# A change to a kernel

A Trainium2 kernel in raw Bass. Each change is traced through the code before it is run; then its result is given, and at the end why.

## The inputs

The reference program's inputs, by name, type and shape:

~~~text
L0_attn_x: float32 [1, 1024, 512]
L0_attn_Wq: float32 [4096, 512]
L0_attn_Wk: float32 [1024, 512]
L0_attn_Wv: float32 [1024, 512]
L0_attn_Wo: float32 [512, 4096]
L0_attn_q_norm_w: float32 [128]
L0_attn_k_norm_w: float32 [128]
L0_ffn_gate_w: int32 [512, 1792]
L0_ffn_gate_z: int32 [4, 1792]
L0_ffn_gate_s: float32 [4, 1792]
L0_ffn_up_w: int32 [512, 1792]
L0_ffn_up_z: int32 [4, 1792]
L0_ffn_up_s: float32 [4, 1792]
L0_ffn_down_w: int32 [1792, 512]
L0_ffn_down_z: int32 [14, 512]
L0_ffn_down_s: float32 [14, 512]
~~~

## The kernel

This version passes the check below. Parts that the changes do not touch are left out, as marked.

~~~python
from contextlib import ExitStack
import numpy as np
import concourse.bass as bass
from concourse import mybir
F32 = mybir.dt.float32
F32R = mybir.dt.float32r
I32 = mybir.dt.int32
ALU = mybir.AluOpType
ACT = mybir.ActivationFunctionType
P = 128
TOK, DM = 1024, 512
HEADS, GROUPS, HD = 32, 8, 128
PER = HEADS // GROUPS
HID = 1792
QT = TOK // P
KT = DM // P
IT = HID // P
CH = 512
# ... lines 19 to 55 left out
def group_order(first, last):
    out = []
    for j in range(PER):
# ... lines 59 to 62 left out
        if first:
            out += ["kv0"] * (j == 0) + [f"qc1_{nx}"] + [f"w2_{j}"] * w + FIRST_KV[j][j == 0:]
        else:
            out += [f"qc1_{nx}"] * more + [f"w2_{j}"] * w + [f"kv{j}"] * (not last)
# ... lines 67 to 72 left out
class Places:
    def __init__(self, kind, g=None):
        self.order = {"pro": PRO, "first": FIRST, "steady": STEADY, "last": LAST, "epi": EPI}[kind]
        hi = lambda names: sum(map(split_by_act, names))
        a, b = len(PRO), hi(PRO)
        if kind == "pro":
# ... lines 79 to 83 left out
        a, b = a + len(FIRST), b + hi(FIRST)
        self.parity = a % 2
        if kind == "epi":
            self.a, self.b = a + len(STEADY) * (GROUPS - 2) + len(LAST), b + hi(STEADY) * (GROUPS - 2) + hi(LAST)
            self.parity = self.a % 2
            return
        n, m = len(STEADY), hi(STEADY)
        self.a, self.b = g * n + (a - n), g * m + (b - m)
    def n(self, name, more=1):
        return self.a + (self.order.index(name) + more)
    def hi(self, name):
        i = self.order.index(name)
        return self.b + sum(map(split_by_act, self.order[:i + 1]))
    def bank(self, name):
        return (self.parity + self.order.index(name)) % 2
assert len(STEADY) % 2 == 0
def f(ap):
    return ap.bitcast(F32)
# ... lines 102 to 105 left out
def attention(nc, stack, keep, block, x, wq, wkv, wo, slopes, qkw, mats, down_sc):
    sb = lambda n, shape, dt=F32: stack.enter_context(nc.sbuf_tensor(n, shape, dt))
    sem = lambda n: keep["stack"].enter_context(nc.semaphore(n))
    xh, xl, s_acc = keep["xh"], keep["xl"], keep["s"]
    xs = s_acc[:, :].rearrange("p (i n) -> p i n", i=QT)
    sT = s_acc[:, :].rearrange("p (m n) -> p m n", m=KT)
    pt_h, pt_l = sb("pt_h", [P, PT_COLS], F32R), sb("pt_l", [P, PT_COLS], F32R)
    oT_h, oT_l = sb("oT_h", [P, PER, TOK], F32R), sb("oT_l", [P, PER, TOK], F32R)
    kT_h, kT_l = sb("kT_h", [P, TOK], F32R), sb("kT_l", [P, TOK], F32R)
    v_h, v_l = sb("v_h", [P, QT, HD], F32R), sb("v_l", [P, QT, HD], F32R)
    q_h, q_l = sb("q_h", [P, TOK], F32R), sb("q_l", [P, TOK], F32R)
    wq_h, wq_l = sb("wq_h", [P, KT, HD], F32R), sb("wq_l", [P, KT, HD], F32R)
    wkv_h, wkv_l = (keep[n][:, :].rearrange("p (k w) -> p k w", w=2 * HD) for n in ("w0_h", "w0_l"))
    wo_h, wo_l = sb("wo_h", [P, PER, DM], F32R), sb("wo_l", [P, PER, DM], F32R)
    wq_in, wo_in = sb("wq_in", [P, KT, HD]), sb("wo_in", [P, DM])
    kv = keep["stage"][:, 0:QT * 2 * HD].rearrange("p (k w) -> p k w", w=2 * HD)
    wkv_in = keep["stage"][:, QT * 2 * HD:].rearrange("p (k w) -> p k w", w=2 * HD)
    sq = sb("sq", [P, TOK])
    pb = sb("pb", [P, PBUF_COLS])
    rel = sb("rel", [P, TOK])
    junk = sb("junk", [P, HD])
    ident = sb("ident", [P, P])
    sl = sb("sl", [P, HEADS])
    qk_w = sb("qk_w", [P, 2])
    qk = sb("qk", [P, 1])
    cst = sb("cst", [P, 3])
    stats = sb("stats", [P, QT, 6])
    mv = sb("mv", [P, QT, 2])
    var_e = sb("var_e", [P, QT])
    rstd = sb("rstd", [P, QT])
    shift = sb("shift", [P, QT])
    kss, kms, kinv = sb("kss", [P, QT]), sb("kms", [P, QT]), sb("kinv", [P, QT])
    ssum = sb("ssum", [P, QT])
    ms, root, inv, ninv, coef = (sb(n, [P, QT]) for n in ("ms", "root", "inv", "ninv", "coef"))
    low, rsum, rinv = sb("low", [P, QT]), sb("rsum", [P, QT]), sb("rinv", [P, QT])
    S, T, O = keep["S"], keep["T"], keep["O"]
    XN_DVE, XN_ACT = (0, 1, 2, 4, 6), (3, 5, 7)
    LN_BANKS = [T[0][:, :], T[1][:, :]] + [S[n // 2][:, n % 2 * CH:(n % 2 + 1) * CH] for n in range(4)]
    x_in = [sem(f"x_in{i}") for i in range(QT)]
    tab_in = sem("tab_in")
    wq_ld, wkv_ld, wo_ld = sem("wq_ld"), sem("wkv_ld"), sem("wo_ld")
    wq_split, wkv_split, wo_split = sem("wq_split"), sem("wkv_split"), sem("wo_split")
# ... lines 148 to 150 left out
    warm, qk_ready = sem("warm"), sem("qk_ready")
    tr_ready, tr_hi, tr_lo = sem("tr_ready"), sem("tr_hi"), sem("tr_lo")
    out_ready, out_hi, out_free = keep["out_ready"], sem("out_hi"), keep["out_free"]
    kss_ready, kms_ready, kinv_ready, kn_ready, v_ready = (
        sem("kss_ready"), sem("kms_ready"), sem("kinv_ready"), sem("kn_ready"), sem("v_ready"))
    kt_ready, kt_hi, kt_lo = sem("kt_ready"), sem("kt_hi"), sem("kt_lo")
    ms_ready = sem("ms_ready")
    root_ready, coef_ready = sem("root_ready"), sem("coef_ready")
    bias_ready, scores_ready, logits_ready = sem("bias_ready"), sem("scores_ready"), sem("logits_ready")
    exps_ready, rinv_ready, probs_ready = sem("exps_ready"), sem("rinv_ready"), sem("probs_ready")
    wq_hi, wkv_hi, wo_hi, v_hi_done = sem("wq_hi"), sem("wkv_hi"), sem("wo_hi"), sem("v_hi_done")
    SETUP = 6
    ffn_in, ffn_f = staging(keep["stage"])
    slot = {"gate": slice(0, CH), "up": slice(CH, 2 * CH)}
    ffn_ld, ffn_diff, ffn_scaled, ffn_hi, ffn_ready = (
        {k: keep[f"{k}_{n}"] for k in ffn_in} for n in ("ld", "diff", "scaled", "w_hi", "w_ready"))
    def pbuf(idx, t):
        a, w = PBUF[idx % 4]
        return pb[:, a:a + (t + 1) * P]
    def pt_lot(pt, t, n):
        k0, m = parts(t)[n]
        c, ql = t // CT, t % CT
        if k0 == 0 and c == 1:
            return pt[:, 0:4 * CH].rearrange("p (k w) -> p k w", w=CH)[:, :, ql * P:(ql + 1) * P]
        a = DIAG[c] + ql * P
        return pt[:, a:a + m * STEP].rearrange("p (k w) -> p k w", w=STEP)[:, :, 0:P]
# ... lines 177 to 183 stand in the diff
        sp.dma_start(sl[:, :], slopes).then_inc(tab_in, 16)
        sp.dma_start(qk_w[:, :], qkw).then_inc(tab_in, 16)
        sp.dma_start(wo_in[:, :], wo[0]).then_inc(wo_ld, 16)
        sp.dma_start(keep["dsc"][:, :, :], down_sc).then_inc(keep["dsc_in"], 16)
        def group(g, last=False):
            for j in range(PER):
                h = g * PER + j
                if last and j == 1:
                    sp.wait_ge(v_ready, GROUPS)
                    sp.wait_ge(wkv_split, GROUPS + 1)
                    ffn_load(0)
                if j == 0 and not last:
                    sp.wait_ge(wkv_split, g + 2)
                    sp.dma_start(wkv_in[:, :, :], wkv[g + 1]).then_inc(wkv_ld, 16)
# ... lines 198 to 216 left out
    def _(pool):
# ... lines 218 to 222 left out
        g_.iota(rel[:, :], pattern=[[1, TOK]], base=-(TOK - P), channel_multiplier=-1,
# ... lines 224 to 227 left out
        g_.affine_select(out=rel[:, :], in_=rel[:, :], compare_op=ALU.is_ge, fill=MASKED, base=TOK - P,
                         pattern=[[-1, TOK]], channel_multiplier=1).then_inc(setup, 1)
        for c in range(NC):
            a, _, _ = pt_range(c, CT * c + 3)
            for pt in (pt_h, pt_l):
                g_.memset(f(pt[:, a:a + P]), 0.0).then_inc(setup, 1)
        def lo_part(lo, src, hi, hi_done, done, n):
            pool.wait_ge(hi_done, n + 1)
            g_.tensor_tensor(lo, src, f(hi), ALU.subtract).then_inc(done, 1)
        def wq_lo(h):
# ... lines 238 to 245 stand in the diff
            cs = slice(c * CT, (c + 1) * CT)
            n = h * 2 + (1 - c)
            pool.wait_ge(ms_ready, n + 1)
            half = lambda k: cst[:, k:k + 1].to_broadcast([P, CT])
            g_.tensor_tensor(inv[:, cs], ms[:, cs], half(0), ALU.pow).then_inc(root_ready, 1)
            pool.wait_ge(root_ready, n * 2 + 1)
            g_.tensor_tensor(root[:, cs], ms[:, cs], inv[:, cs], ALU.mult).then_inc(root_ready, 1)
            g_.tensor_tensor(ninv[:, cs], inv[:, cs], half(2), ALU.mult).then_inc(coef_ready, 1)
            pool.wait_ge(root_ready, n * 2 + 2)
            slope = sl[:, bass.ds(h, 1)] if not isinstance(h, int) else sl[:, h:h + 1]
            g_.tensor_tensor(coef[:, cs], root[:, cs], slope.to_broadcast([P, CT]),
                             ALU.mult).then_inc(coef_ready, 1)
        def bias(h, idx):
# ... lines 259 to 269 left out
            g_.tensor_tensor(pbuf(idx, t), rel[:, TOK - w:TOK], coef[:, t:t + 1].to_broadcast([P, w]),
                             ALU.mult).then_inc(bias_ready, 1)
        def k_inv(g, c):
            cs = slice(c * CT, (c + 1) * CT)
# ... lines 274 to 276 left out
        def k_norm(g, c):
            cs = slice(c * CT, (c + 1) * CT)
            k_inv(g, c)
            pool.wait_ge(kinv_ready, NC * g + c + 1)
            g_.tensor_tensor(kv[:, cs, 0:HD], kv[:, cs, 0:HD],
                             kinv[:, cs].rearrange("p (k o) -> p k o", o=1).to_broadcast([P, CT, HD]),
                             ALU.mult).then_inc(kn_ready, 1)
        def ln_rows(n):
            ts = slice(2 * n, 2 * n + 2)
            pool.wait_ge(ln_var, n + 1)
            g_.tensor_tensor(rstd[:, ts], var_e[:, ts], cst[:, 0:1].to_broadcast([P, 2]), ALU.pow).then_inc(ln_rstd, 1)
            pool.wait_ge(ln_rstd, n + 1)
            if n > 0:
                i = 2 * n + 1
                g_.tensor_scalar(shift[:, i:i + 1], mv[:, i, 0:1], rstd[:, i:i + 1], -1.0, ALU.mult,
# ... lines 292 to 304 stand in the diff
        bias(0, 1)
        def group(g, kind):
            at = Places(kind, g)
            last = kind == "last"
            for j in range(PER):
                h = g * PER + j
                more = not (last and j == PER - 1)
                bias(h, 2)
                bias(h, 3)
                if j == 0 and not last and kind != "first":
                    wkv_lo(g + 1)
# ... lines 316 to 319 left out
                if j == 0:
                    lo_part(v_l[:, :, :], kv[:, :, HD:2 * HD], v_h[:, :, :], v_hi_done, v_ready, g)
# ... lines 322 to 326 left out
                if last and j == 2:
                    for k in ffn_in:
                        pool.wait_ge(ffn_diff[k], 1)
                        g_.tensor_tensor(ffn_f[k], ffn_f[k], ffn_in[k][2], ALU.mult).then_inc(ffn_scaled[k], 1)
                if last and j == 3:
                    for k in ffn_in:
                        pool.wait_ge(ffn_hi[k], 1)
                        g_.tensor_tensor(keep["w0_l"][:, slot[k]], ffn_f[k], f(keep["w0_h"][:, slot[k]]),
                                         ALU.subtract).then_inc(ffn_ready[k], 1)
# ... lines 336 to 347 left out
    def _(act):
        a_ = nc.scalar
        def lot(h, t, n):
            m = parts(t)[n][1]
            act.wait_ge(tr_ready, part_no(h, (t, n)) + 1)
            bank = T[place_in_head(h, (t, n)) % 2]
            a_.activation(pt_lot(pt_h, t, n), bank[:, 0:m * P].rearrange("p (k w) -> p k w", w=P),
                          ACT.Copy).then_inc(tr_hi, 1)
# ... lines 356 to 358 left out
        def exp(h, idx):
            t = TILES[idx]
            act.wait_ge(logits_ready, h * QT + (idx + 1))
            a_.activation(pbuf(idx, t), pbuf(idx, t), ACT.Exp, bias=low[:, idx:idx + 1], scale=-1.0,
                          accum_out=rsum[:, idx:idx + 1]).then_inc(exps_ready, 1)
        def q_hi(at, name):
            cs = slice(CH * (name[2] == "1"), CH * (name[2] == "1") + CH)
            act.wait_ge(out_ready, at.n(name))
            a_.activation(q_h[:, cs], O[at.bank(name)][:, :], ACT.Copy)
            a_.activation(sq[:, cs], O[at.bank(name)][:, :], ACT.Square).then_inc(out_hi, 1)
        def v_hi(at, name, j):
            cs = slice(CH * (name[1] == "1"), CH * (name[1] == "1") + CH)
            act.wait_ge(out_ready, at.n(name))
            a_.activation(oT_h[:, j, cs], O[at.bank(name)][:, :], ACT.Copy).then_inc(out_hi, 1)
        def k_squares(at, names, g):
            for name in names:
                act.wait_ge(out_free, at.n(name))
                for k in (2 * int(name[2]), 2 * int(name[2]) + 1):
                    if not (isinstance(g, int) and g * QT + k == 0):
                        act.wait_ge(kss_ready, g * QT + k)
                    a_.activation(junk[:, :], kv[:, k, 0:HD], ACT.Square,
                                  accum_out=kss[:, k:k + 1]).then_inc(kss_ready, 1)
        def wq_hi_part(h):
            act.wait_ge(wq_ld, h * 16 + 16)
            a_.activation(wq_h[:, :, :], wq_in[:, :, :], ACT.Copy).then_inc(wq_hi, 1)
        def wkv_hi_part(g):
            act.wait_ge(wkv_ld, g * 16 + 16)
            a_.activation(wkv_h[:, :, :], wkv_in[:, :, :], ACT.Copy).then_inc(wkv_hi, 1)
        def kT_hi_part(g, cs):
            a_.activation(kT_h[:, cs], S[0][:, cs], ACT.Copy, scale=qk[:, 0:1]).then_inc(kt_hi, 1)
        def wo_hi_part(h, j):
            act.wait_ge(wo_ld, h * 16 + 16)
            a_.activation(wo_h[:, j, :], wo_in[:, :], ACT.Copy).then_inc(wo_hi, 1)
        pro = Places("pro")
        def ln_hi(tiles):
            for i in tiles:
                act.wait_ge(tr_ready, i + 1)
                a_.activation(xh[:, :, i * P:(i + 1) * P], LN_BANKS[i % 6].rearrange("p (k w) -> p k w", w=P),
                              ACT.Copy).then_inc(tr_hi, 1)
        def ln_rows(i):
# ... lines 399 to 423 stand in the diff
            if kind != "first":
                act.wait_ge(kt_ready, g + 2)
                kT_hi_part(g, slice(0, TOK))
            for j in range(PER):
                h = g * PER + j
                more = not (kind == "last" and j == PER - 1)
                prev = not (kind == "first" and j == 0)
                if prev:
                    lots(h - 1, 1)
# ... lines 433 to 435 left out
                elif kind == "steady":
                    wkv_hi_part(g + 1)
                if kind == "first" and j == 0:
                    act.wait_ge(kt_ready, 2)
                    kT_hi_part(0, slice(CH, TOK))
# ... lines 441 to 452 left out
                if j == 0:
                    a_.activation(v_h[:, :, :], kv[:, :, HD:2 * HD], ACT.Copy).then_inc(v_hi_done, 1)
# ... lines 455 to 463 left out
                if kind == "first":
                    k_squares(at, FIRST_KV[j][:2 - j], 1)
                elif kind != "last":
                    k_squares(at, [f"kv{j}"], g + 1)
# ... lines 468 to 470 left out
                if kind == "first" and j == 1:
                    k_squares(at, ["kv3"], 1)
                v_hi(at, f"v1_{j}", j)
                exp(h, 7)
                if kind == "last" and j == 2:
                    for k in ffn_in:
                        act.wait_ge(ffn_scaled[k], 1)
                        a_.activation(keep["w0_h"][:, slot[k]], ffn_f[k], ACT.Copy).then_inc(ffn_hi[k], 1)
# ... lines 479 to 486 left out
    def _(dve):
        v_ = nc.vector
        def ln_stats(tiles):
            for i in tiles:
                dve.wait_ge(x_in[i], 16)
                v_.bn_stats(stats[:, i, :], xs[:, i, :]).then_inc(ln_st, 1)
        def ln_variance(n):
            for i in (2 * n, 2 * n + 1):
                dve.wait_ge(ln_st, i + 1)
                v_.bn_aggr(mv[:, i, :], stats[:, i, :]).then_inc(ln_mv, 1)
            dve.wait_ge(ln_mv, 2 * n + 2)
            ts = slice(2 * n, 2 * n + 2)
            v_.tensor_scalar(var_e[:, ts], mv[:, ts, 1], LN_EPS, None, ALU.add).then_inc(ln_var, 1)
        def ln_lo(tiles):
            for i in tiles:
                dve.wait_ge(tr_hi, i + 1)
                cs = slice(i * P, (i + 1) * P)
                v_.tensor_tensor(xl[:, :, cs], LN_BANKS[i % 6].rearrange("p (k w) -> p k w", w=P),
                                 f(xh[:, :, cs]), ALU.subtract).then_inc(tr_lo, 1)
        v_.memset(f(pt_h[:, 0:P + CH]), 0.0).then_inc(warm, 1)
        def ln_rows(i):
# ... lines 508 to 544 stand in the diff
            bank = T[place_in_head(h, (t, n)) % 2]
            v_.tensor_tensor(pt_lot(pt_l, t, n), bank[:, 0:m * P].rearrange("p (k w) -> p k w", w=P),
                             f(pt_lot(pt_h, t, n)), ALU.subtract).then_inc(tr_lo, 1)
        def lots(h, t):
            for n in range(len(parts(t))):
                lot(h, t, n)
        def logits(h, idx):
            t = TILES[idx]
            n = h * QT + (idx + 1)
            dve.compute_val(n)
            dve.wait_ge(setup, SETUP + 5)
            dve.wait_ge(bias_ready, n)
            dve.wait_ge(scores_ready, n)
            v_.tensor_tensor_reduce(out=pbuf(idx, t), in0=S[idx % 2][:, BASE[t]:BASE[t] + (t + 1) * P],
                                    in1=pbuf(idx, t), scale=ninv[:, t:t + 1], scalar=3e38, op0=ALU.add,
                                    op1=ALU.min, accum_out=low[:, idx:idx + 1]).then_inc(logits_ready, 1)
        def normalise(h, idx):
            dve.wait_ge(exps_ready, h * QT + (idx + 1))
            v_.reciprocal(rinv[:, idx:idx + 1], rsum[:, idx:idx + 1]).then_inc(rinv_ready, 1)
            t = TILES[idx]
            dve.wait_ge(rinv_ready, h * QT + (idx + 1))
            v_.tensor_scalar(pbuf(idx, t), pbuf(idx, t), rinv[:, idx:idx + 1], None, ALU.mult
                             ).then_inc(probs_ready, 1)
        def q_lo(at, name):
            cs = slice(CH * (name[2] == "1"), CH * (name[2] == "1") + CH)
            dve.wait_ge(out_hi, at.hi(name))
            v_.tensor_tensor(q_l[:, cs], O[at.bank(name)][:, :], f(q_h[:, cs]), ALU.subtract).then_inc(out_free, 1)
        def v_lo(at, name, j):
            cs = slice(CH * (name[1] == "1"), CH * (name[1] == "1") + CH)
            dve.wait_ge(out_hi, at.hi(name))
            v_.tensor_tensor(oT_l[:, j, cs], O[at.bank(name)][:, :], f(oT_h[:, j, cs]),
                             ALU.subtract).then_inc(out_free, 1)
        def mean_sq(h, c, part, bank):
            cs = slice(c * CT, (c + 1) * CT)
            n = h * 2 + (2 - c)
            dve.wait_ge(tr_ready, part + 1)
            v_.tensor_reduce(out=ssum[:, cs], in_=bank[:, :].rearrange("p (k w) -> p k w", w=P),
                             axis=mybir.AxisListType.X, op=ALU.add).then_inc(tr_lo, 1)
            dve.wait_ge(tr_lo, part + 1)
            v_.tensor_scalar(ms[:, cs], ssum[:, cs], HD * RMS_EPS, None, ALU.add).then_inc(ms_ready, 1)
        def kv_copy(at, names, g):
            for name in names:
                k = 2 * int(name[2])
                dve.wait_ge(v_ready, g)
                dve.wait_ge(out_ready, at.n(name))
                v_.tensor_copy(kv[:, k:k + 2, :], O[at.bank(name)][:, :].rearrange("p (k w) -> p k w", w=2 * HD)
                               ).then_inc(out_free, 1)
        def k_mean_sq(g, c):
            cs = slice(c * CT, (c + 1) * CT)
            dve.wait_ge(kss_ready, g * QT + (c + 1) * CT)
            v_.tensor_scalar(kms[:, cs], kss[:, cs], 1.0 / HD, RMS_EPS, ALU.mult, ALU.add).then_inc(kms_ready, 1)
        def kT_lo_part(cs):
            v_.scalar_tensor_tensor(out=kT_l[:, cs], in0=S[0][:, cs], scalar=qk[:, 0:1], in1=f(kT_h[:, cs]),
                                    op0=ALU.mult, op1=ALU.subtract).then_inc(kt_lo, 1)
        def project(at, name, unit, begin=False):
            m, c = divmod(unit, NC)
            dst = sT[:, m, c * CH:(c + 1) * CH]
            dve.wait_ge(out_ready, at.n(name))
            if begin:
                v_.tensor_copy(dst, O[at.bank(name)][:, :]).then_inc(out_free, 1)
            else:
                v_.tensor_tensor(dst, O[at.bank(name)][:, :], dst, ALU.add).then_inc(out_free, 1)
        def first_k_norm(c):
            dve.wait_ge(kinv_ready, c + 1)
            for k in range(c * CT, (c + 1) * CT):
# ... lines 610 to 624 stand in the diff
            at = Places(kind, g)
            last = kind == "last"
            if kind != "first":
                normalise(g * PER - 1, 7)
                dve.wait_ge(kt_hi, g + 2)
                kT_lo_part(slice(0, TOK))
            for j in range(PER):
                h = g * PER + j
                nx = (j + 1) % PER
                more = not (last and j == PER - 1)
# ... lines 635 to 648 left out
                elif kind == "first":
                    dve.wait_ge(kt_hi, 2)
                    kT_lo_part(slice(CH, TOK))
                    q_lo(at, f"qc0_{j}")
                    dve.wait_ge(coef_ready, 2)
                    v_.tensor_scalar(pbuf(0, TILES[0]), rel[:, :], coef[:, QT - 1:QT], None, ALU.mult
# ... lines 655 to 663 left out
                mean_sq(h, 0, part_no(h, "ss0"), T[0])
# ... lines 665 to 673 left out
                if j == 2 and not last:
                    k_mean_sq(g + 1, 0)
# ... lines 676 to 684 left out
                if kind == "first" and j == 0:
                    kv_copy(at, ["kv0"], 1)
# ... lines 687 to 699 left out
                elif not last:
                    kv_copy(at, [f"kv{j}"], g + 1)
                if more:
                    mean_sq(h + 1, 1, part_no(h, "ss1"), T[place_in_head(h, "ss1") % 2])
                logits(h, 6)
                if j == PER - 1 and not last:
                    k_mean_sq(g + 1, 1)
                lots(h, 3)
                if kind == "first" and j == 1:
                    kv_copy(at, ["kv3"], 1)
# ... lines 710 to 715 left out
                if last and j == 1:
                    for k, (w_i, z_i, _) in ffn_in.items():
                        dve.wait_ge(ffn_ld[k], 48)
                        v_.tensor_tensor(ffn_f[k], w_i, z_i, ALU.subtract).then_inc(ffn_diff[k], 1)
# ... lines 720 to 730 left out
        for name, k in zip(EPI[3:], (None, "gate", "up", None, None, None)):
            project(epi, name, int(name[1]))
            if k is not None:
                dve.wait_ge(ffn_ld[k], 2 * 48)
                dve.wait_ge(ffn_ready[k], 1)
                v_.tensor_tensor(ffn_f[k], ffn_in[k][0], ffn_in[k][1], ALU.subtract).then_inc(ffn_diff[k], 1)
    @block.tensor
    def _(pe):
        mm = nc.tensor.matmul
        def products(out, terms, between=None, done=0):
            n = 0
            for ah, al, bh, bl in terms:
                for a, b in ((ah, bh), (ah, bl), (al, bh)):
                    ins = mm(out, a, b, start=(n == 0), stop=(n == 3 * len(terms) - 1))
# ... lines 745 to 747 left out
            return ins
        def take(at, name):
            first2 = at.order is PRO and at.order.index(name) < 2
            if not first2:
                pe.wait_ge(out_free, at.n(name, more=-1))
            return O[at.bank(name)]
        def lot(h, t, n):
            idx = TILES.index(t)
            k0, m = parts(t)[n]
            no = part_no(h, (t, n))
            pe.wait_ge(probs_ready, h * QT + (idx + 1))
            pe.wait_ge(tr_lo, no - 1)
            bank = T[place_in_head(h, (t, n)) % 2]
            for k in range(m):
                ins = nc.tensor.transpose(bank[:, k * P:(k + 1) * P],
                                          pbuf(idx, t)[:, (k0 + k) * P:(k0 + k + 1) * P], ident[:, :])
            ins.then_inc(tr_ready, 1)
# ... lines 765 to 767 left out
        def scores(h, idx):
            t = TILES[idx]
            if not (isinstance(h, int) and h == 0 and idx < 2):
                pe.wait_ge(logits_ready, h * QT + (idx - 1))
            bank = S[idx % 2]
            qs = slice(t * P, (t + 1) * P)
            cuts = CUTS[t]
            for q, last in ((q_h, False), (q_l, True)):
                for k0, w in cuts:
                    out = bank[:, BASE[t] + k0:BASE[t] + k0 + w]
                    if not last:
                        mm(out, q[:, qs], kT_h[:, k0:k0 + w], start=True, stop=False)
                        mm(out, q[:, qs], kT_l[:, k0:k0 + w], start=False, stop=False)
                    else:
# ... lines 782 to 799 stand in the diff
            last_t = c * CT
            pe.wait_ge(tr_lo, part_no(h, last_lot(last_t)) + 1)
            if wait is not None:
                pe.wait_ge(v_ready, wait)
            n = CT * (c + 1)
            for kt in range(n):
                a, w, q0 = pt_range(c, kt)
                o = out[:, q0:q0 + w]
                for i, (v, pt) in enumerate(((v_h, pt_h), (v_h, pt_l), (v_l, pt_h))):
                    ins = mm(o, v[:, kt, :], pt[:, a:a + w], start=(kt + i == 0), stop=(kt == n - 1 and i == 2))
                    for work in (between or {}).get(3 * kt + i + 1, ()):
                        work()
            ins.then_inc(out_ready, 1)
        def q_proj(at, name, h, between=None):
            c = int(name[2])
            out = take(at, name)
            pe.wait_ge(wq_split, h + 1)
            cs = slice(c * CH, (c + 1) * CH)
            products(out[:, :], [(wq_h[:, k, :], wq_l[:, k, :], xh[:, k, cs], xl[:, k, cs]) for k in range(KT)],
                     between).then_inc(out_ready, 1)
        def squares(hi, c, part, bank):
            pe.wait_ge(out_hi, hi)
            pe.wait_ge(tr_lo, part - 1)
            for k in range(CT):
                a = (c * CT + k) * P
                ins = nc.tensor.transpose(bank[:, k * P:(k + 1) * P], sq[:, a:a + P], ident[:, :])
            ins.then_inc(tr_ready, 1)
        def kv_proj(at, name, g, between=None):
            out = take(at, name)
            pe.wait_ge(wkv_split, g + 2)
            for i in range(2):
                if at.order is PRO:
                    pe.wait_ge(tr_lo, 2 * int(name[2]) + i + 1)
                a = (2 * int(name[2]) + i) * P
                ins = products(out[:, i * 2 * HD:(i + 1) * 2 * HD],
                               [(xh[:, k, a:a + P], xl[:, k, a:a + P], wkv_h[:, k, :], wkv_l[:, k, :])
                                for k in range(KT)], between, i * 3 * KT)
            ins.then_inc(out_ready, 1)
        def k_transposes(tiles):
            for k in tiles:
                ins = nc.tensor.transpose(S[0][:, k * P:(k + 1) * P], kv[:, k, 0:HD], ident[:, :])
            ins.then_inc(kt_ready, 1)
        def first_k_transposes(c):
            pe.wait_ge(kn_ready, c + 1)
            k_transposes(range(c * CT, (c + 1) * CT))
        def project(at, name, unit, h0, j0, outputs):
# ... lines 846 to 848 left out
            pe.wait_ge(out_free, outputs)
            ms_, cs = slice(m * P, (m + 1) * P), slice(c * CH, (c + 1) * CH)
            products(out[:, :], [(wo_h[:, j, ms_], wo_l[:, j, ms_], oT_h[:, j, cs], oT_l[:, j, cs])
                                 for j in (j0, j0 + 1)]).then_inc(out_ready, 1)
        def idle_matmuls(n):
            for _ in range(n):
                mm(O[1][:, :], pt_h[:, 0:P], pt_h[:, P:P + CH], start=True, stop=True)
        def ln_transposes(i):
            if i in XN_DVE:
                pe.wait_ge(xn_by_dve, XN_DVE.index(i) + 1)
            else:
                pe.wait_ge(xn_by_act, XN_ACT.index(i) + 1)
            if i >= 6:
                pe.wait_ge(tr_lo, i - 5)
            for k in range(KT):
                ins = nc.tensor.transpose(LN_BANKS[i % 6][:, k * P:(k + 1) * P],
                                          xs[:, i, k * P:(k + 1) * P], ident[:, :])
            ins.then_inc(tr_ready, 1)
        def first_kv0():
            out = O[pro.bank("kv0")]
            for i in range(2):
# ... lines 870 to 886 stand in the diff
        ln_transposes(0)
# ... lines 888 to 895 stand in the diff
        def group(g, kind):
# ... lines 897 to 904 stand in the diff
                k_transposes(range(QT))
            for j in range(PER):
                h = g * PER + j
                nx = (j + 1) % PER
                more = not (last and j == PER - 1)
                prev = not (kind == "first" and j == 0)
                def w_unit(n, h=h, j=j):
                    if kind == "first" and j < 2:
                        return
# ... lines 914 to 919 left out
                if j > 0:
                    q_proj(at, f"qc0_{j}", h, {6: [lambda h=h: lots(h - 1, 0), lambda h=h: scores(h, 1)]})
                elif prev:
                    q_proj(at, f"qc0_{j}", h, {6: [lambda h=h: lots(h - 1, 0)]})
                if j == 0 and prev:
                    pe.wait_ge(kt_lo, g + 2)
# ... lines 926 to 928 left out
                def squares0(h=h, j=j):
                    squares(at.hi(f"qc0_{j}"), 0, part_no(h, "ss0"), T[0])
# ... lines 931 to 942 left out
                if more:
                    q_proj(at, f"qc1_{nx}", h + 1, {6: [lambda h=h: lot(h, 5, 1)]})
# ... lines 945 to 953 left out
                def squares1(h=h, nx=nx):
                    squares(at.hi(f"qc1_{nx}"), 1, part_no(h, "ss1"), T[place_in_head(h, "ss1") % 2])
                now = FIRST_KV[j][j == 0:2 - j] if kind == "first" else [f"kv{j}"] * (not last)
                if now:
                    kv_proj(at, now[0], g + 1, {3 * KT: [squares1]})
# ... lines 959 to 962 left out
                if kind == "first" and j == 1:
                    kv_proj(at, "kv3", 1)
# ... lines 965 to 976 left out
        def first_gate(c):
            pe.wait_ge(ffn_ready["gate"], 1)
            pe.wait_ge(logits_ready, HEADS * QT - 1)
            cs = slice(c * CH, (c + 1) * CH)
            w = [(keep["w0_h"][:, k * P:(k + 1) * P], keep["w0_l"][:, k * P:(k + 1) * P]) for k in range(KT)]
            products(S[0][:, cs], [(w[k][0], w[k][1], xh[:, k, cs], xl[:, k, cs]) for k in range(KT)]
# ... lines 983 to 992 left out
        pe.wait_ge(logits_ready, HEADS * QT)
    epi = Places("epi")
    return epi.n("v0_0"), epi.n(EPI[-1])
def ffn(nc, stack, keep, block, last_pv, outputs, xT, mats, outT):
    sb = lambda n, shape, dt=F32: stack.enter_context(nc.sbuf_tensor(n, shape, dt))
    sem = lambda n: stack.enter_context(nc.semaphore(n))
# ... lines 999 to 1006 left out
    for n, k in enumerate(KIND[:2]):
# ... lines 1008 to 1012 left out
    h_h = [sb(f"h_h{n}", [P, TOK], F32R) for n in range(2)]
    h_l = [sb(f"h_l{n}", [P, TOK], F32R) for n in range(2)]
    yT = sb("yT", [P, KT, TOK])
    xt = sb("xt", [P, KT, TOK])
# ... lines 1017 to 1032 left out
    out_ready, out_free = keep["out_ready"], keep["out_free"]
    LOADS = {"gate": 3, "up": 3, "down": 2}
    @block.sync
    def _(sp):
# ... lines 1037 to 1043 left out
        sp.wait_ge(out_ready, last_pv)
        load("down", 0, first=True)
        sp.wait_ge(out_free, outputs)
# ... lines 1047 to 1059 left out
    def _(pool):
        g_ = nc.gpsimd
        def scale(k, i):
            pool.wait_ge(w_diff[k], i + 1)
            g_.tensor_tensor(w_f[k], w_f[k], staged[k][2], ALU.mult).then_inc(w_scaled[k], 1)
# ... lines 1065 to 1068 left out
        def hidden_lo(i, c, b):
            cs = slice(c * CH, (c + 1) * CH)
            pool.wait_ge(h_hi, i * NC + (c + 1))
            g_.tensor_tensor(h_l[b][:, cs], hid[c][:, :], f(h_h[b][:, cs]), ALU.subtract).then_inc(h_lo, 1)
# ... lines 1073 to 1089 left out
        pool.wait_ge(out_ready, last_pv)
# ... lines 1091 to 1103 left out
    def _(act):
        a_ = nc.scalar
        def weights(k, i, b, wait=None):
# ... lines 1107 to 1109 left out
            a_.activation(w_h[k][b][:, :], w_f[k], ACT.Copy).then_inc(w_hi[k], 1)
        def silu_y(n):
# ... lines 1112 to 1115 left out
            a_.activation(silu_ps(n), yT[:, m, c * CH:(c + 1) * CH], ACT.Silu).then_inc(silu_ready, 1)
        def step(i, b, first=False, last=False):
# ... lines 1118 to 1121 left out
            for c in range(NC):
# ... lines 1123 to 1126 left out
                a_.activation(sg[c][:, :], gate_ps[c][:, :], ACT.Silu).then_inc(sg_ready, 1)
# ... lines 1128 to 1133 left out
                a_.activation(h_h[b][:, cs], hid[c][:, :], ACT.Copy).then_inc(h_hi, 1)
# ... lines 1135 to 1141 left out
        act.wait_ge(out_ready, last_pv)
# ... lines 1143 to 1152 left out
    def _(dve):
        v_ = nc.vector
        def hidden(i, c, first=False):
# ... lines 1156 to 1159 left out
            v_.tensor_tensor(hid[c][:, :], sg[c][:, :], up_ps[c][:, :], ALU.mult).then_inc(hid_ready, 1)
        def add(i, units):
            for u in units:
# ... lines 1163 to 1166 left out
                if isinstance(i, int) and i == 0:
                    v_.tensor_scalar(dst, y_ps[u % 4][:, :], sc, None, ALU.mult).then_inc(y_added, 1)
# ... lines 1169 to 1172 left out
        def diff(i, kinds):
            for k in kinds:
# ... lines 1175 to 1177 left out
                v_.tensor_tensor(w_f[k], staged[k][0], staged[k][1], ALU.subtract).then_inc(w_diff[k], 1)
# ... lines 1179 to 1199 left out
        def times_s(n):
# ... lines 1201 to 1204 left out
            v_.tensor_tensor(dst, silu_ps(n), sT[:, m, cs], ALU.mult).then_inc(prod_ready, 1)
        def last_add(n):
# ... lines 1207 to 1212 left out
            v_.scalar_tensor_tensor(out=dst, in0=y_ps[u % 4][:, :], scalar=dsc[:, i, m:m + 1], in1=dst,
                                    op0=ALU.mult, op1=ALU.add).then_inc(y_added, 1)
# ... lines 1215 to 1226 left out
        for n, (m, c) in enumerate(UNIT[POOL_UNITS:], POOL_UNITS):
            cs = slice(c * CH, (c + 1) * CH)
            dve.wait_ge(prod_ready, n + 1)
            v_.tensor_tensor(xt[:, m, cs], silu_ps(n), xt[:, m, cs], ALU.add).then_inc(fin_by_dve, 1)
    @block.tensor
    def _(pe):
        mm = nc.tensor.matmul
        def gate_up(i, c, b, first=False, kinds=KIND[:2]):
            cs = slice(c * CH, (c + 1) * CH)
            for k, ps, ready, free in (("gate", gate_ps, gate_ready, sg_ready), ("up", up_ps, up_ready, hid_ready)):
# ... lines 1237 to 1242 left out
                for kt in range(KT):
                    ws = slice(kt * P, (kt + 1) * P)
                    for a, x_ in ((w_h, xh), (w_h, xl), (w_l, xh)):
                        ins = mm(ps[c][:, :], a[k][b][:, ws], x_[:, kt, cs], start=(n == 0), stop=(n == 3 * KT - 1))
                        n += 1
                ins.then_inc(ready, 1)
        def y_units(i, b, units, first=False, place=None):
            pe.wait_ge(w_ready["down"], i + 1)
            for u in units:
# ... lines 1252 to 1261 left out
                mm(out, w_l["down"][b][:, ms_], h_h[b][:, cs], start=False, stop=True).then_inc(y_ready, 1)
        gate_up(0, 0, 0, first=True, kinds=("up",))
        gate_up(0, 1, 0, first=True, kinds=("up",))
        pe.wait_ge(out_free, outputs)
# ... lines 1266 to 1288 left out
def program(nc, x, xT, wq, wkv, wo, slopes, qkw, gate, up, down, down_sc, outT):
    with ExitStack() as keep_stack:
        keep_stack.enter_context(nc.sbuf_tensor("front", [P, 224], F32))
        keep = {
            "xh": keep_stack.enter_context(nc.sbuf_tensor("xh", [P, KT, TOK], F32R)),
            "xl": keep_stack.enter_context(nc.sbuf_tensor("xl", [P, KT, TOK], F32R)),
            "s": keep_stack.enter_context(nc.sbuf_tensor("s_acc", [P, KT * TOK], F32)),
        }
        keep["stack"] = keep_stack
        keep["stage"] = keep_stack.enter_context(nc.sbuf_tensor("stage", [P, 6 * CH], F32))
        for n in ("w0_h", "w0_l"):
            keep[n] = keep_stack.enter_context(nc.sbuf_tensor(n, [P, 2 * CH], F32R))
        keep["dsc"] = keep_stack.enter_context(nc.sbuf_tensor("dsc", [P, IT, KT], F32))
        keep_stack.enter_context(nc.sbuf_tensor("pad", [P, ROW - IT * KT], F32))
        keep["dsc_in"] = keep_stack.enter_context(nc.semaphore("dsc_in"))
        for k in ("gate", "up", "down"):
            for n in ("ld", "diff", "scaled", "w_hi", "w_ready"):
                keep[f"{k}_{n}"] = keep_stack.enter_context(nc.semaphore(f"{k}_{n}"))
        keep["out_ready"] = keep_stack.enter_context(nc.semaphore("out_ready"))
        for n, cols in (("S", 2 * CH), ("T", CH), ("O", CH)):
            keep[n] = [keep_stack.enter_context(nc.psum_tensor(f"{n}{i}", [P, cols], F32)) for i in range(2)]
        keep["gate_ready"], keep["out_free"] = (keep_stack.enter_context(nc.semaphore(n)) for n in ("gate_ready", "out_free"))
# ... lines 1311 to 1353 left out
~~~

## The check

Each version is built for the chip and then run in the instruction-level simulator with its race detector on. The run must end, and the outputs must be finite and agree with the reference within bounds. A version can fail by a data race, a semaphore race, a deadlock, NaN or inf, wrong values, a read of memory that it has not written, or a refusal by the build. The simulator fills memory that was never written with NaN and refuses most reads of bytes that still belong to an earlier tile. The race detector takes semaphore waits and drains, with what follows from them, as order. Queue order serves between TensorE's matmuls and transposes, except in the row-tile case below; on another engine it does not order a compute instruction's write after an earlier compute instruction's read, whatever the distance. It also counts as data races, when nothing orders them, two engines on one PSUM bank and 32-partition quadrant, reads included; two matmuls from different row tiles of one tiling mode into one bank and quadrant; and two Pool instructions in which different Q7 cores both read or both write the same 16 partitions, the cores being counted from each operand's start partition. A wait on an engine's compute instruction covers its earlier compute instructions. Most reads of SBUF or PSUM bytes last written under another tensor's name are refused, padding included.

## Change 1, to the kernel above

~~~diff
--- before.py
+++ after.py
@@ -177,7 +177,7 @@
     @block.sync
     def _(sp):
         for i in range(QT):
-            if i == 4:
+            if i == 2:
                 sp.dma_start(wkv_in[:, :, :], wkv[0]).then_inc(wkv_ld, 16)
             sp.dma_start(xs[:, i, :], x[i]).then_inc(x_in[i], 16)
         sp.dma_start(wq_in[:, :, :], wq[0]).then_inc(wq_ld, 16)
@@ -238,8 +238,9 @@
             lo_part(wq_l[:, :, :], wq_in[:, :, :], wq_h[:, :, :], wq_hi, wq_split, h)
         def wkv_lo(g):
             lo_part(wkv_l[:, :, :], wkv_in[:, :, :], wkv_h[:, :, :], wkv_hi, wkv_split, g + 1)
-        def wkv_lo_first():
-            lo_part(wkv_l[:, 0:2, :], wkv_in[:, 0:2, :], wkv_h[:, 0:2, :], wkv_hi, wkv_split, 0)
+        def wkv_lo_first(n):
+            ks = slice(2 * n, 2 * n + 2)
+            lo_part(wkv_l[:, ks, :], wkv_in[:, ks, :], wkv_h[:, ks, :], wkv_hi, wkv_split, n)
         def wo_lo(h, j):
             lo_part(wo_l[:, j, :], wo_in[:, :], wo_h[:, j, :], wo_hi, wo_split, h)
         def norms(h, c):
@@ -292,13 +293,15 @@
                                  ALU.mult).then_inc(ln_shift, 1)
         pool.wait_ge(setup, SETUP + 5)
         ln_rows(0)
+        wkv_lo_first(0)
+        wkv_lo_first(1)
         ln_rows(1)
-        wkv_lo_first()
         ln_rows(2)
         wq_lo(0)
         ln_rows(3)
         k_inv(0, 0)
         k_inv(0, 1)
+        wkv_lo(1)
         pool.wait_ge(tab_in, 32)
         norms(0, 1)
         pool.wait_ge(bias_ready, 1)
@@ -399,25 +402,39 @@
             act.wait_ge(ln_shift, XN_ACT.index(i) + 1)
             a_.activation(xs[:, i, :], xs[:, i, :], ACT.Identity, bias=shift[:, i:i + 1],
                           scale=rstd[:, i:i + 1]).then_inc(xn_by_act, 1)
-        ln_hi(range(0, 1))
+        def first_kv_copy(n):
+            act.wait_ge(out_ready, pro.n(f"kv{n}"))
+            a_.activation(kv[:, 2 * n:2 * n + 2, :], O[pro.bank(f"kv{n}")][:, :].rearrange("p (k w) -> p k w", w=2 * HD),
+                          ACT.Copy).then_inc(out_free, 1)
+        def last_kv_squares():
+            act.wait_ge(out_ready, pro.n("kv3"))
+            for i, k in enumerate((6, 7)):
+                act.wait_ge(kss_ready, k)
+                a_.activation(junk[:, :], O[pro.bank("kv3")][:, i * 2 * HD:i * 2 * HD + HD], ACT.Square,
+                              accum_out=kss[:, k:k + 1]).then_inc(kss_ready, 1)
         act.wait_ge(wkv_ld, 16)
         for n in range(2):
             ks = slice(2 * n, 2 * n + 2)
             a_.activation(wkv_h[:, ks, :], wkv_in[:, ks, :], ACT.Copy).then_inc(wkv_hi, 1)
-        ln_hi(range(1, 2))
+        ln_hi(range(0, 2))
         ln_rows(3)
         ln_hi(range(2, 4))
         wq_hi_part(0)
+        first_kv_copy(0)
         ln_rows(5)
         ln_hi(range(4, 6))
         k_squares(pro, ["kv0"], 0)
+        first_kv_copy(1)
+        k_squares(pro, ["kv1"], 0)
         ln_rows(7)
         ln_hi(range(6, 8))
-        k_squares(pro, ["kv1", "kv2", "kv3"], 0)
+        first_kv_copy(2)
+        k_squares(pro, ["kv2"], 0)
+        last_kv_squares()
+        wkv_hi_part(1)
         act.wait_ge(qk_ready, 1)
         act.wait_ge(kt_ready, 1)
         kT_hi_part(0, slice(0, CH))
-        wkv_hi_part(1)
         q_hi(pro, "qc1_0")
         def group(g, kind):
             at = Places(kind, g)
@@ -508,37 +525,30 @@
             dve.wait_ge(ln_rstd, i // 2 + 1)
             v_.tensor_scalar(xs[:, i, :], xs[:, i, :], mv[:, i, 0:1], rstd[:, i:i + 1], ALU.subtract,
                              ALU.mult).then_inc(xn_by_dve, 1)
-        def first_kv_copy(n):
-            dve.wait_ge(out_ready, pro.n(f"kv{n}"))
-            v_.tensor_copy(kv[:, 2 * n:2 * n + 2, :], O[pro.bank(f"kv{n}")][:, :].rearrange("p (k w) -> p k w", w=2 * HD)
+        def last_kv_copy():
+            dve.wait_ge(kss_ready, QT)
+            dve.wait_ge(out_free, pro.n("kv2"))
+            v_.tensor_copy(kv[:, 6:8, :], O[pro.bank("kv3")][:, :].rearrange("p (k w) -> p k w", w=2 * HD)
                            ).then_inc(out_free, 1)
         pro = Places("pro")
         ln_stats(range(0, 2))
         ln_variance(0)
-        ln_stats(range(2, 3))
         ln_rows(0)
         ln_rows(1)
-        ln_stats(range(3, 4))
+        ln_stats(range(2, 4))
         ln_variance(1)
         ln_lo(range(0, 1))
-        dve.wait_ge(wkv_hi, 2)
-        v_.tensor_tensor(wkv_l[:, 2:4, :], wkv_in[:, 2:4, :], f(wkv_h[:, 2:4, :]), ALU.subtract).then_inc(wkv_split, 1)
+        ln_rows(2)
         ln_lo(range(1, 2))
-        ln_rows(2)
-        ln_stats(range(4, 5))
+        ln_stats(range(4, 6))
+        ln_variance(2)
         ln_lo(range(2, 4))
-        ln_stats(range(5, 6))
-        ln_variance(2)
-        first_kv_copy(0)
         ln_rows(4)
-        ln_stats(range(6, 8))
+        ln_stats(range(6, 7))
+        ln_lo(range(4, 6))
+        ln_stats(range(7, 8))
         ln_variance(3)
-        ln_lo(range(4, 6))
         ln_rows(6)
-        first_kv_copy(1)
-        ln_lo(range(6, 8))
-        dve.wait_ge(tab_in, 32)
-        v_.tensor_tensor(qk[:, :], qk_w[:, 0:1], qk_w[:, 1:2], ALU.mult).then_inc(qk_ready, 1)
         def lot(h, t, n):
             m = parts(t)[n][1]
             dve.wait_ge(tr_hi, hi_no(h, (t, n)) + 1)
@@ -610,15 +620,15 @@
                 ins = v_.tensor_scalar(kv[:, k, 0:HD], kv[:, k, 0:HD], kinv[:, k:k + 1], None, ALU.mult)
             ins.then_inc(kn_ready, 1)
         k_mean_sq(0, 0)
-        first_kv_copy(2)
+        dve.wait_ge(tab_in, 32)
+        v_.tensor_tensor(qk[:, :], qk_w[:, 0:1], qk_w[:, 1:2], ALU.mult).then_inc(qk_ready, 1)
+        ln_lo(range(6, 8))
         first_k_norm(0)
-        first_kv_copy(3)
+        k_mean_sq(0, 1)
+        last_kv_copy()
+        first_k_norm(1)
         dve.wait_ge(kt_hi, 1)
         kT_lo_part(slice(0, CH))
-        k_mean_sq(0, 1)
-        dve.wait_ge(wkv_hi, 3)
-        v_.tensor_tensor(wkv_l[:, :, :], wkv_in[:, :, :], f(wkv_h[:, :, :]), ALU.subtract).then_inc(wkv_split, 1)
-        first_k_norm(1)
         q_lo(pro, "qc1_0")
         mean_sq(0, 1, QT, T[1])
         def group(g, kind):
@@ -782,18 +792,15 @@
                         ins = mm(out, q[:, qs], kT_h[:, k0:k0 + w], start=False, stop=True)
             ins.then_inc(scores_ready, 1)
         pro = Places("pro")
-        def first_scores():
-            qs = slice(TOK - P, TOK)
-            for k0 in range(0, TOK, CH):
-                pe.wait_ge(kt_lo, k0 // CH + 1)
-                ks = slice(k0, k0 + CH)
-                mm(S[0][:, ks], q_h[:, qs], kT_h[:, ks], start=True, stop=False)
-                mm(S[0][:, ks], q_h[:, qs], kT_l[:, ks], start=False, stop=False)
+        def first_scores(n):
+            qs, ks = slice(TOK - P, TOK), slice(n * CH, (n + 1) * CH)
+            pe.wait_ge(kt_lo, n + 1)
+            mm(S[0][:, ks], q_h[:, qs], kT_h[:, ks], start=True, stop=False)
+            mm(S[0][:, ks], q_h[:, qs], kT_l[:, ks], start=False, stop=False)
             pe.wait_ge(out_free, pro.n("qc1_0"))
-            for k0 in range(0, TOK, CH):
-                ks = slice(k0, k0 + CH)
-                ins = mm(S[0][:, ks], q_l[:, qs], kT_h[:, ks], start=False, stop=True)
-            ins.then_inc(scores_ready, 1)
+            ins = mm(S[0][:, ks], q_l[:, qs], kT_h[:, ks], start=False, stop=True)
+            if n == 1:
+                ins.then_inc(scores_ready, 1)
         def values(at, name, h, wait, between=None):
             c = int(name[1])
             out = take(at, name)
@@ -870,17 +877,14 @@
                 pe.wait_ge(tr_lo, i + 1)
                 o, ts = out[:, i * 2 * HD:(i + 1) * 2 * HD], slice(i * P, (i + 1) * P)
                 for k in range(KT):
-                    if i == 0 and k % 2 == 0:
-                        pe.wait_ge(wkv_hi, k // 2 + 1)
                     mm(o, xh[:, k, ts], wkv_h[:, k, :], start=(k == 0), stop=False)
                     mm(o, xl[:, k, ts], wkv_h[:, k, :], start=False, stop=False)
-                if i == 1:
-                    ln_transposes(2)
-                pe.wait_ge(wkv_split, 2)
+                ln_transposes(2 + i)
                 for k in range(KT):
+                    if i == 0 and k % 2 == 0:
+                        pe.wait_ge(wkv_split, k // 2 + 1)
                     ins = mm(o, xh[:, k, ts], wkv_l[:, k, :], start=False, stop=(k == KT - 1))
             ins.then_inc(out_ready, 1)
-            ln_transposes(3)
         pe.wait_ge(warm, 1)
         idle_matmuls(11)
         pe.wait_ge(setup, SETUP + 5)
@@ -888,8 +892,8 @@
         ln_transposes(1)
         idle_matmuls(4)
         first_kv0()
-        for n in (1, 2):
-            kv_proj(pro, f"kv{n}", 0, {8: [lambda n=n: ln_transposes(2 * n + 2)], 16: [lambda n=n: ln_transposes(2 * n + 3)]})
+        kv_proj(pro, "kv1", 0, {12: [lambda: ln_transposes(4)], 14: [lambda: ln_transposes(5)]})
+        kv_proj(pro, "kv2", 0, {18: [lambda: ln_transposes(6)], 22: [lambda: ln_transposes(7)]})
         kv_proj(pro, "kv3", 0)
         pe.wait_ge(tr_lo, QT)
         q_proj(pro, "qc1_0", 0, {4: [lambda: first_k_transposes(0)]})
@@ -897,8 +901,9 @@
             at = Places(kind, g)
             last = kind == "last"
             if kind == "first":
-                q_proj(at, "qc0_0", 0, {8: [lambda: squares(pro.hi("qc1_0"), 1, QT, T[1])]})
-                kv_proj(at, "kv0", 1, {2: [lambda: first_k_transposes(1)], 12: [first_scores]})
+                q_proj(at, "qc0_0", 0, {5: [lambda: first_k_transposes(1)],
+                                        9: [lambda: squares(pro.hi("qc1_0"), 1, QT, T[1])]})
+                kv_proj(at, "kv0", 1, {2: [lambda: first_scores(0)], 8: [lambda: first_scores(1)]})
             else:
                 pe.wait_ge(kn_ready, NC * (g + 1))
                 pe.wait_ge(logits_ready, g * (PER * QT) - 1)
~~~

### Trace

1. Hunks in order.
- SP: `wkv[0]` is loaded before x tile 2 instead of tile 4 (`wkv_in`, `wkv_ld`).
- Pool: `wkv_lo_first(n)` covers both halves of `wkv_l`. It runs twice before `ln_rows(1)`, and `wkv_lo(1)` is added after `k_inv(0, 1)`.
- ACT: it takes over `first_kv_copy` for kv0 to kv2 and gains `last_kv_squares`, which reads the kv3 bank. `wkv_hi_part(1)` moves up.
- DVE prologue: its kv copies and both wkv subtractions go, stats/lo/rows are reordered, and `last_kv_copy` is new.
- DVE tail: qk, `ln_lo(6..7)`, `k_mean_sq(0, 1)`, `last_kv_copy` and `first_k_norm(1)` are reordered.
- PE: `first_scores` is split, `first_kv0` has new waits, and the `between` keys move.

2. SP and `wkv_split`. Pool now gives 1 (after `wkv_hi` 1), 2 (after `wkv_hi` 2) and 3 (`lo_part` with n = 2, after `wkv_hi` 3). All three come from one engine. SP reloads `wkv_in` at `wkv_split` 2, after both lo reads and, through `hi_done`, both hi reads. The steady group's `wkv_lo(2)` waits for `wkv_hi` 4, so the counts continue.

3. Does `first_kv0` still have `wkv_h`, with the `wkv_hi` waits removed? It waits for `tr_lo` 1. DVE's `ln_lo(0)` waits for `tr_hi` 1, and ACT issues `ln_hi(range(0, 2))` after both wkv copies. A wait on that ACT instruction covers the earlier ones. `wkv_l` has its waits 1 and 2 before k = 0 and k = 2. These hold.

4. Can the early prologue stall?
- Pool's two lo parts need only `wkv_ld` and ACT, so `ln_rows(1)` follows once `ln_var` is 2. DVE computes that variance before `ln_lo(0)`.
- `ln_transposes(2)` needs `xn_by_dve` 3, which DVE reaches after `ln_lo(0)`.
- `ln_transposes(3)` needs `xn_by_act` 1, which follows `ln_shift` 1.
- ACT's `first_kv_copy(0)` needs `out_ready` 1, and PE reaches that without anything ACT issues later.

5. The middle trips.
- kv1 at keys 12 and 14 runs transposes 4 and 5. Key 12 falls at the end of the first half; the counting lines 745 to 747 are left out, but a key of 3*KT is used elsewhere. Transpose 4 needs DVE `ln_rows(4)`, which follows `ln_lo(2..3)`. Transpose 5 needs ACT `ln_rows(5)`, which follows `first_kv_copy(0)`.
- kv2 needs `out_free` 1 and `tr_lo` 5 and 6. Transpose 6 needs `xn_by_dve` 5. Transpose 7 needs ACT `ln_rows(7)`, which comes after `first_kv_copy(1)` at `out_ready` 2.
- kv3 needs `tr_lo` 7 and 8. DVE issues them after `k_mean_sq(0, 0)` at `kss_ready` 4, which ACT gives after squaring kv1, before `ln_rows(7)`.
No cycle appears.

6. `out_free`: ACT gives 1, 2, 3. DVE waits for 3 in `last_kv_copy` and then gives 4. `q_lo` gives 5. The two engines' increments are ordered, so no wait can be met by the wrong one. PE reuses bank 1 for `qc0_0` at 4, after the kv3 copy.

7. Bank sharing on kv3. `last_kv_squares` reads O[1] on ACT and `last_kv_copy` reads O[1] on DVE. The second waits for `kss_ready` QT = 8, so the two reads do not overlap. `junk` and `kss` are guarded at 6 and 7.

8. `wkv_hi_part(1)` overwrites `wkv_h` before the old `kt_ready` wait. ACT has already waited for `out_ready` of kv3 in `last_kv_squares`, so PE's prologue reads are done. Pool's `wkv_lo(1)` follows `wkv_hi` 3 and inherits that order for `wkv_l`.

9. First k norm, half 0. DVE scales kv tiles 0 to 3. ACT wrote and squared these, and `k_mean_sq(0, 0)` waited for `kss_ready` 4, which covers ACT's copies 0 and 1. `kinv_ready` 1 covers the scale. This half is ordered.

10. First k norm, half 1, in issue order on DVE:
- `k_mean_sq(0, 1)` waits for `kss_ready` 8 and increments `kms_ready` to 2.
- `last_kv_copy` writes `kv[:, 6:8, :]` and increments `out_free` to 4.
- `first_k_norm(1)` waits for `dve.wait_ge(kinv_ready, c + 1)`, that is 2, then scales k = 4, 5, 6, 7 in place.

Tiles 4 and 5 are ACT's, covered by `kss_ready` 8. Tiles 6 and 7 are read and rewritten right after DVE's own copy. Does any wait cover that copy? `kinv_ready` 2 comes from Pool's `k_inv(0, 1)`. The kms it depends on is produced before the copy was issued, so it says nothing about the copy. Nobody on DVE waits for `out_free` 4 before k = 6.

In the old order the copy was followed by ACT's squares of kv and DVE's wait for `kss_ready` 8, which carried the order back. Squaring straight from PSUM removed that path.

11. Does queue order rescue it? The Trainium skill's Vector engine page says the drain does not make a same-engine read-after-write safe; a semaphore, or one intervening DVE op, removed the stale reads it measured. Here k = 4 and k = 5 intervene, so values may come out right. The check, however, takes semaphore waits and drains as order and grants queue order only to TensorE. The copy's write and the k = 6 read, and the two writes, are left unordered.

12. The remaining places. `first_k_transposes(1)` writes the upper bank of S[0] while ACT and DVE read the lower one. `first_scores(0)` waits for `kt_lo` 1 and `first_scores(1)` for `kt_lo` 2, each covering both readers of its half; `take` for kv0 already needs `out_free` 5, so q is complete. DVE reaches `kt_lo` 2 before `q_lo` of `qc0_0`, and ACT's upper kT part needs only `kt_ready` 2, given at key 5. ACT's v copy is behind `kt_ready` 2, which follows `kn_ready` 2 and so the kv3 copy.

13. Weighing: no stall, miscount or missing weight data was found. The one open access is `last_kv_copy` into `kv[:, 6:8, :]` followed by the in-place scale of tiles 6 and 7 on DVE without a wait. It is present on every schedule. The forecast is a data race report; the doubt is whether the detector accepts a write-then-read on one engine with two instructions between.

Verdict before the run: it fails with a data race (chance of passing: 27 in 100).

### Result

The version failed with a data race.

~~~text
RaceCondition: Single-core race (core 0)
READ(stage) without proper synchronization with prior op WRITE(stage) which is DVE instruction #42, but this READ is only synchronized with DVE instructions through #41.
Prior Instruction I-3743 : DVE TensorCopy wait:S[out_free]>=3 out=[dt.float32@stage_set+1536:[[3072, 128], [1, 512]]] in=[dt.float32@O1_set:[[512, 128], [1, 512]]]  update:S[out_free]++1
Current Instruction I-3747 : DVE TensorScalarPtr out=[dt.float32@stage_set+1536:[[3072, 128], [1, 128]]] in=[dt.float32@stage_set+1536:[[3072, 128], [1, 128]], dt.float32@kinv_set+6:[[8, 128], [1, 1]]] op0=AluOpType.mult reverse0=False op1=AluOpType.bypass reverse1=False apply_transpose=False is_tensor_scalar_addr=False is_scalar_tensor_tensor=False is_tensor_tensor_scan=False negate_second_output=False 
~~~

## Trying a fix

Step 10 found this. I-3743, DVE #42, is `last_kv_copy` raising `out_free` to 4; I-3747 is the `k = 6` scale, `kinv_set+6`, ordered only through #41. A DVE wait for `pro.n("kv3")` before `first_k_norm(1)` supplies the missing order and covers `k = 7`.

~~~diff
--- before.py
+++ after.py
@@ -627,4 +627,5 @@
         k_mean_sq(0, 1)
         last_kv_copy()
+        dve.wait_ge(out_free, pro.n("kv3"))
         first_k_norm(1)
         dve.wait_ge(kt_hi, 1)
~~~

The wait counts the copy's own increment, so both scales of tiles 6 and 7 follow its write. It cannot stall: 1 to 3 come from ACT before the copy starts, and 5 comes from `q_lo`, issued later on DVE, so no later increment can meet the wait early. No count changes. The remaining doubt is a second fault behind this report, most likely in the reordered first group, where some lines are left out. Chance of passing: 85 in 100.

The patched version passed the check.

The run confirms that a wait for `out_free` 4 gives the missing order and that no second fault stood behind it in the simulator; the patched version was not run on a chip. The patch cures the fault and keeps the change. It stands before k = 4, so the scales of tiles 4 and 5, which do not touch the copy's bytes, wait too.

## Why change 1 failed

The deciding rule is the check's: queue order does not serve on DVE. Before the change, ACT's squares of `kv` stood between the copy and the scale, and DVE's wait for them carried the order back. The Trainium skill's Vector engine page denies that the drain makes such a read safe, but reports that one intervening op removed the measured stale reads. Two intervene here; whether a chip would read stale bytes is not settled, and it was not run.

The trace in hindsight. Step 10 decided it: it asked whether any wait covers DVE's own copy, and found that `kinv_ready` 2 goes back to an increment issued before the copy. Step 11 held as well, in refusing queue order as a rescue.

Step 13's doubt, "whether the detector accepts a write-then-read on one engine with two instructions between", is settled: it does not. Step 11's remark that values may come out right was not run. The patched version also settles the stall doubts of steps 4 and 5 and the bank sharing of step 7 for the simulator. Step 5 rested in part on the left-out counting lines and said so; step 6's numbers for `qc0_0` and step 12's for `kv0` rest on the unprinted order of `FIRST`.

To carry over. When a copy moves to just before an in-place update on the same queue of an engine other than TensorE, or its reader on another engine is redirected to the source, check that a semaphore wait or a drain still orders the update after the copy. A wait that goes back to the copy or to a later compute instruction of its engine serves; one that goes back only to an earlier instruction does not.
